# A change to a kernel

A Trainium2 kernel in raw Bass. Each change is traced through the code before it is run; then its result is given, and at the end why.

## The inputs

The reference program's inputs, by name, type and shape:

~~~text
L0_attn_x: float32 [2, 1024, 512]
L0_attn_log_decay: float32 [16]
L0_attn_Wq: float32 [512, 512]
L0_attn_Wk: float32 [512, 512]
L0_attn_Wv: float32 [512, 512]
L0_attn_Wo: float32 [512, 512]
L0_attn_Wg1: float32 [512, 32]
L0_attn_Wg2: float32 [32, 512]
L0_attn_norm_w: float32 [512]
L0_ffn_W1: float32 [2048, 512]
L0_ffn_W2: float32 [512, 2048]
L0_ffn_W3: float32 [2048, 512]
L1_attn_z: float32 [4, 512, 512]
L1_attn_W_bc: float32 [128, 512]
L1_attn_W_dt: float32 [512, 64]
L1_attn_b_dt: float32 [512]
L1_attn_A_log: float32 [512, 32]
L1_attn_D_param: float32 [512]
L1_ffn_w_gate_up: float32 [4096, 512]
L1_ffn_w_down: float32 [512, 2048]
~~~

## The kernel

This version passes the check below. Parts that the changes do not touch are left out, as marked.

~~~python
from contextlib import ExitStack
import concourse.bass as bass
from concourse import mybir
F32 = mybir.dt.float32
F32R = mybir.dt.float32r
BF16 = mybir.dt.bfloat16
I32 = mybir.dt.int32
ALU = mybir.AluOpType
ACT = mybir.ActivationFunctionType
P = 128
D = 512
KD = D // P
# ... lines 13 to 18 left out
NH, HD = 16, 32
HPT = P // HD
CH = 128
# ... lines 22 to 24 left out
EPS = 1e-5
SILU = "silu_and_others"
LOG_EXP = "natural_log_exp_and_others"
HC = 4
NC = HID // P
UNITS = NC // HC
SW = 64
NSL = D // SW
E_DIFF, E_POS, E_MASK, E_REV = (i * P for i in range(4))
EW = E_REV + 1
# ... lines 35 to 40 stand in the diff
        self.nc, self.ctx = nc, ctx
    def sb(self, name, shape, dt=F32):
        return self.ctx.enter_context(self.nc.sbuf_tensor(name, shape, dt))
    def ps(self, name, shape, dt=F32):
        return self.ctx.enter_context(self.nc.psum_tensor(name, shape, dt))
    def sem(self, name):
        return self.nc.alloc_semaphore(name)
class Joint:
# ... lines 49 to 54 stand in the diff
            q.sb("beside_first_w13", [P, KD, D])
            self.brep, self.crep = q.sb("b_rep", [P, 2, TT]), q.sb("c_rep", [P, 2, TT])
            self.delta_x = q.sb("delta_in_x_lo", [P, 2, KD, TT])
            q.sb("beside_second_w13", [P, KD, D])
            self.stack = q.sb("stack", [3 * 32, 2, P // 32, TT], BF16)
            self.silu = q.sb("v_or_silu_in_h_lo", [P, 6, TT])
            self.kT = q.sb("kT", [P, KD, TT])
        self.hi = p.sb("attn_w_hi_or_x_hi_w13", [P, 4, KD, D], F32R)
        self.lo = p.sb("attn_w_lo_or_x_lo_w13", [P, 4, KD, D], F32R)
        self.ring = p.sb("h_lo", [P, 6, TT], F32R)
        self.hc_rest, self.mean = p.sb("h_times_c_rest", [P, 3, TT]), p.sb("mean_or_rank", [P, TT])
        self.gate, self.up = p.ps("gate_or_scores", [P, TT]), p.ps("up_or_scores", [P, TT])
        self.w13 = [half[:, 2].rearrange("p (b s) t -> p b s t", b=2) for half in (self.hi, self.lo)]
        self.raw13, self.raw2, self.st13 = ([p.sem(f"{n}{b}") for b in range(2)] for n in ("raw13_in", "raw2_in", "w13_stored"))
        self.hi13, self.lo13, self.xh, self.xl = (p.sem(n) for n in ("w13_hi", "w13_lo", "norm_x_hi", "norm_x_lo"))
        self.g, self.u, self.sg = (p.sem(n) for n in ("gate_done", "up_done", "silu_done"))
def tok(t):
    return slice(t * TT, (t + 1) * TT)
def three_passes(pe, out, w_hi, w_lo, x_hi, x_lo, first, last):
    pe.matmul(out, w_hi, x_hi, start=first, stop=False)
    pe.matmul(out, w_hi, x_lo, start=False, stop=False)
    return pe.matmul(out, w_lo, x_hi, start=False, stop=last)
# ... lines 77 to 83 stand in the diff
        had = [p.sb("had_a", [P, NC, SW]), p.sb("had_b", [P, NC, SW])]
        small = p.sb("attn_small", [P, NH + KD + KD + 1])
        ldt, ldf, nw = small[:, 0:NH], small[:, NH:NH + KD], small[:, NH + KD:NH + 2 * KD]
        wg1 = p.sb("wg1", [P, KD, HD])
        wg2 = p.sb("wg2", [P, D])
        dmask = p.sb("decay_st", [P, HPT, KD, CH])
        qdec = joint.silu[:, 5].rearrange("p (m c) -> p m c", m=KD)
        kdec = p.sb("k_decay", [P, D])
        cdec = p.sb("chunk_decay", [P, KD])
        xh = p.sb("attn_x_hi", [P, KD, TT], F32R)
# ... lines 94 to 101 left out
        part = joint.silu[:, 4]
        st = p.sb("state", [P, KD, HD])
        sq = pr[:, :, :, :].rearrange("p a b c -> p a (b c)")
        og, on = sig, sq
        lsq = kd
# ... lines 107 to 114 left out
        u_ps = p.ps("u_ps", [P, KD, HD])
        proj = p.ps("proj", [P, 2, TT])
        g1_ps = o_ps[:, :, :].rearrange("p m c -> p (m c)")
        s_sm, s_early, s_const, s_aw = p.sem("attn_small_in"), p.sem("const_early_in"), p.sem("const_in"), [p.sem(f"attn_w{i}_in") for i in range(4)]
        s_x = [p.sem(f"x_in{t}") for t in range(NT)]
        s_wh, s_wl = p.sem("attn_w_hi_ready"), p.sem("attn_w_lo_ready")
# ... lines 121 to 123 left out
        s_pj = p.sem("proj_done")
        s_at, s_dt = p.sem("proj_taken_by_act"), p.sem("proj_taken_by_dve")
# ... lines 126 to 158 left out
        class Round:
# ... lines 160 to 163 left out
            def at(self, name, m=0):
                return self.base + [i for i, n in enumerate(self.items) if n == name][m]
# ... lines 166 to 182 left out
        with nc.Block() as block:
            @block.sync
            def _(sp):
# ... lines 186 to 189 left out
                def load_w(i):
                    if i >= 2:
                        sp.wait_ge(s_wl, i - 1)
                    sp.dma_start(raws[i % 2][:, :, :], aw_d[i]).then_inc(s_aw[i], 16)
                sp.dma_start(early[:, 0:EW], en).then_inc(s_early, 16)
                sp.dma_start(ldt, ld_tok).then_inc(s_early, 16)
                sp.dma_start(ldf, ld_feat).then_inc(s_early, 16)
                for k in range(KD):
                    sp.dma_start(x[:, k, 0:TT], x_dram[:, k, 0:TT]).then_inc(s_x0[k], 16)
                    sp.dma_start(raws[0][:, k, :], aw_d[0][:, k, :]).then_inc(s_w0[k], 16)
# ... lines 200 to 206 stand in the diff
                sp.dma_start(wg2[:, :], wg2_d).then_inc(s_sm, 16)
                load_w(3)
                for t in range(1, NT):
                    load_x(t)
                def store_slice(j):
                    sp.wait_ge(s_had, 2 * j + 2)
                    sp.dma_start(w2h[:, :, j * SW:(j + 1) * SW], had[1][:, :, :]).then_inc(s_w2h, 16)
                def load_blocks(blocks):
                    for i in blocks:
                        if i >= SLOTS:
# ... lines 217 to 224 left out
                for rd in ROUNDS[:NT]:
# ... lines 226 to 229 left out
                    sp.wait_ge(s_pj, rd.done("had0", 1))
# ... lines 231 to 235 left out
                    sp.wait_ge(s_pj, rd.done("had1", 1))
# ... lines 237 to 258 left out
            def _(pe):
                def body(rd):
# ... lines 261 to 266 left out
                    def project(name, w, m, hi, lo, ready=None):
                        out = bank(name, m)
                        for k in range(KD):
                            if ready is not None:
                                for sem, value in ready(k):
                                    pe.wait_ge(sem, value)
                            mm = three_passes(pe, out, aw_hi[:, w, k, m * P:(m + 1) * P],
                                              aw_lo[:, w, k, m * P:(m + 1) * P],
                                              hi[:, k, :], lo[:, k, :], k == 0, k == KD - 1)
                        mm.then_inc(s_pj, 1)
                    def mean_parts():
# ... lines 278 to 297 stand in the diff
                        for m in range(KD):
                            if rd.tail:
                                pe.wait_ge(*by_piece(m, s_sq, NT, p_sq))
                            pe.matmul(bank("norm", m), const[:, C_HEAD:C_HEAD + P], sq[:, m, :]).then_inc(s_pj, 1)
                    def outputs(ms=range(KD)):
                        for m in ms:
                            project("wo", 3, m, onh, onl, (lambda k: [(s_ol, KD * rd.prev + k + 1)]) if m == 0 else None)
                    def transform(i):
                        pe.wait_ge(s_bf, BF * (2 * t + i) + BF)
                        for half in range(2):
                            out = bank(f"had{i}", half)
                            rows = had[0][:, half * (NC // 2):(half + 1) * (NC // 2), :]
                            pe.matmul(out, const[:, C_HAD:C_HAD + P],
                                      rows.rearrange("p c d -> p (c d)")).then_inc(s_pj, 1)
                    def gate_partial_sums():
# ... lines 313 to 316 left out
                        for k in range(KD):
                            mm = pe.matmul(g1_ps[k * HD:(k + 1) * HD, :], wg1[:, k, :], x[:, k, tok(t)],
                                           tile_position=(0, k * HD))
                        mm.then_inc(s_g1p, 1)
                    def scores_of(c, heads):
# ... lines 322 to 325 left out
                        for m in range(KD):
                            for j in heads:
                                r = slice(j * HD, (j + 1) * HD)
                                mm = pe.matmul(scores[j][:, m, :], kT[r, m, cs], qT[r, m, cs])
                                if m == KD - 1:
                                    mm.then_inc(s_sc, 1)
                    def from_state(c):
# ... lines 333 to 338 left out
                        for m in range(KD):
                            for j in range(HPT):
                                r = slice(j * HD, (j + 1) * HD)
                                pe.matmul(o_ps[r, m, :], st[r, m, :], qd[r, m, cs], start=(m == 0), stop=(m == KD - 1),
                                          skip_group_check=True, tile_position=(j * HD, j * HD))
                    def state_update(c):
                        pe.wait_ge(*rd.out("kT", c))
                        for m in range(KD):
                            for j in range(HPT):
                                hs = slice((m * HPT + j) * HD, (m * HPT + j + 1) * HD)
                                mm = pe.matmul(u_ps[j * HD:(j + 1) * HD, m, :], kd[:, c, hs], v[:, c, hs],
                                               tile_position=(0, j * HD))
                        mm.then_inc(s_u, 1)
                    def from_chunk(c):
                        pe.wait_ge(s_pr, HPT * (CPT * t + c + 1))
                        for m in range(KD):
                            for j in range(HPT):
                                hs = slice((m * HPT + j) * HD, (m * HPT + j + 1) * HD)
                                mm = pe.matmul(o_ps[j * HD:(j + 1) * HD, m, :], v[:, c, hs], pr[:, j, m, :],
                                               start=False, stop=True, skip_group_check=True, tile_position=(0, j * HD))
                        mm.then_inc(s_o, 1)
                    def first_ffn_chunk(branch):
                        for k in range(KD):
# ... lines 362 to 366 left out
                            mm = three_passes(pe, (joint.gate, joint.up)[branch][:, :], ffn_w[0][:, branch, 0, ks],
                                              ffn_w[0][:, branch, 1, ks], ffn_xh[:, k], ffn_xl[:, k], k == 0, k == KD - 1)
                        mm.then_inc((joint.g, joint.u)[branch], 1)
# ... lines 370 to 373 left out
                        outputs()
                        return
                    if rd.norms_x:
                        mean_parts()
                    if not rd.first:
                        pe.wait_ge(s_xl, KD * t + 1)
                    for m in range(KD):
                        project("q", 0, m, xh, xl,
                                (lambda k: [by_piece(k, s_xl, 1, p_xl), by_piece(k, s_wl, 1, p_wl)])
                                if rd.first and m == 0 else None)
# ... lines 384 to 390 stand in the diff
                    if rd.first:
                        pe.wait_ge(s_wl, 2)
                    else:
                        norms()
                    if rd.norms_x:
                        sum_of_parts("vb", "vp")
                    for m in range(KD):
                        project("k", 1, m, xh, xl)
                    gate_partial_sums()
                    if rd.first:
                        pe.wait_ge(s_wl, 3)
                    for c in range(CPT):
                        out = bank("v", c)
                        cs = slice(c * CH, (c + 1) * CH)
                        for k in range(KD):
                            mm = three_passes(pe, out, xh[:, k, cs], xl[:, k, cs],
                                              aw_hi[:, 2, k, :], aw_lo[:, 2, k, :], k == 0, k == KD - 1)
                        mm.then_inc(s_pj, 1)
                    pe.wait_ge(s_g1, t + 1)
                    for m in range(KD):
                        pe.matmul(bank("gate", m), wg2[:, m * P:(m + 1) * P], part[:, :]).then_inc(s_pj, 1)
                    transform(1)
                    for c in range(CPT):
                        out = bank("kT", c)
                        for m in range(KD):
                            mm = pe.transpose(out[:, m * P:(m + 1) * P], kT[:, m, c * CH:(c + 1) * CH],
                                              const[:, C_ID:C_ID + P])
                        mm.then_inc(s_pj, 1)
# ... lines 419 to 433 left out
            def _(act):
# ... lines 435 to 452 left out
                def body(rd):
                    t = rd.t
                    def take(name, out, f, scale=1.0, ms=range(KD)):
                        for m in ms:
                            act.wait_ge(s_pj, rd.done(name, m))
# ... lines 458 to 462 left out
                    def take_parts(name):
                        act.wait_ge(s_pj, rd.done(name))
                        act.mul(part[:, :], rd.bank(name), float(HD) / D).then_inc(s_at, 1)
                    def squares_of_x(ks):
                        for k in ks:
                            if k == KD - 1:
                                act.wait_ge(*rd.out("mb"))
                            else:
                                act.wait_ge(s_lc, (KD - 1) * (t - 2) + k + 1)
                            if k == 0 and t > 2:
                                act.wait_ge(s_ln, KD * (t - 2))
# ... lines 474 to 480 stand in the diff
                        if rd.norms_x:
                            act.wait_ge(s_pj, rd.done("vb"))
                            act.activation(lsq[:, 0], rd.bank("vb"), ACT.Ln, bias=eps).then_inc(s_at, 1)
                        for m in range(KD):
                            act.wait_ge(*rd.out("norm", m))
                            act.activation(sq[:, m], sq[:, m], ACT.Exp, scale=-0.5).then_inc(s_sd, 1)
                        if rd.norms_x:
                            act.wait_ge(*rd.out("vb"))
                            act.activation(lsq[:, 0], lsq[:, 0], ACT.Exp, scale=-0.5).then_inc(s_lr, 1)
                    def high_of_normed():
                        act.wait_ge(s_pj, rd.base if rd.tail else rd.done("v", CPT - 1))
# ... lines 492 to 494 left out
                    def take_transformed(i):
                        for half in range(2):
                            act.wait_ge(s_pj, rd.done(f"had{i}", half))
# ... lines 498 to 502 left out
                    if not rd.first and not rd.tail:
                        blocks_high(beside_chunks(t))
                        act.wait_ge(s_pj, rd.base)
                        act.copy(xh[:, :, :], x[:, :, tok(t)]).then_inc(s_xh, 1)
# ... lines 507 to 509 left out
                    def ffn_x_high():
                        act.wait_ge(s_pj, rd.base)
                        act.wait_ge(s_ln, KD)
                        for k in range(KD):
                            act.copy(ffn_xh[:, k], x[:, k, tok(0)]).then_inc(joint.xh, 1)
# ... lines 515 to 534 left out
                    if rd.tail:
# ... lines 536 to 539 left out
                        act.preload_act_table_set(SILU)
# ... lines 541 to 566 left out
                    act.copy(part[:, :], g1_ps).then_inc(s_g1, 1)
# ... lines 568 to 585 left out
            def _(pool):
# ... lines 587 to 603 left out
                for rd in ROUNDS[:NT]:
                    if not rd.first:
                        blocks_low(beside_chunks(rd.t))
                        pool.wait_ge(s_xh, rd.t + 1)
                        for k in range(KD):
                            pool.tensor_tensor(xl[:, k], x[:, k, tok(rd.t)], xh[:, k].bitcast(F32),
# ... lines 610 to 615 left out
                for k in range(KD):
                    pool.wait_ge(joint.xh, k + 1)
                    pool.tensor_tensor(ffn_xl[:, k], x[:, k, tok(0)], ffn_xh[:, k].bitcast(F32),
# ... lines 619 to 625 left out
            def _(dve):
# ... lines 627 to 653 left out
                def body(rd):
# ... lines 655 to 661 left out
                    def centre_x():
                        dve.wait_ge(s_pj, rd.done("mb"))
                        for k in range(KD):
                            xt = x[:, k, tok(t - 2)]
                            dve.tensor_tensor(xt, xt, rd.bank("mb"), ALU.subtract)\
                               .then_inc(s_dt if k == KD - 1 else s_lc, 1)
                    def scale_x():
                        dve.wait_ge(s_lr, t - 1)
                        for k in range(KD):
                            xt = x[:, k, tok(t - 2)]
                            dve.tensor_tensor(xt, xt, lsq[:, 0], ALU.mult).then_inc(s_ln, 1)
# ... lines 673 to 676 left out
                    def add_outputs(ms=range(KD)):
                        for m in ms:
                            dve.wait_ge(s_pj, rd.done("wo", m))
                            xt = x[:, m, tok(rd.prev)]
# ... lines 681 to 695 left out
                    dve.tensor_tensor(st[:, :, :].rearrange("p m c -> p (m c)").bitcast(I32),
                                      st[:, :, :].rearrange("p m c -> p (m c)").bitcast(I32),
                                      live[:, t:t + 1].to_broadcast([P, KD * HD]),
# ... lines 699 to 707 left out
                    for c in range(CPT):
                        dve.wait_ge(s_pj, rd.done("kT", c))
# ... lines 710 to 713 left out
                    for c in range(CPT):
# ... lines 715 to 719 left out
                        for m in range(KD):
                            mm = dve.scalar_tensor_tensor(out=st[:, m], in0=st[:, m], scalar=cdec[:, m:m + 1],
                                                          in1=u_ps[:, m], op0=ALU.mult, op1=ALU.add)
                        mm.then_inc(s_st, 1)
# ... lines 724 to 740 left out
PIECES = 6 * HC
PER_PASS = UNITS * PIECES
CHUNKS = 2 * NT * NC
LAST_UNIT = 2 * NT * UNITS - 1
# ... lines 745 to 747 left out
ALONE = (UNITS, LAST_UNIT + 1)
DOWN_PIECES = [(m, part) for m in range(KD) for part in range(HC // 2)]
PIECE_AT, GATE_END, UP_END, DOWN_END = {}, {}, {}, {}
def put(tick, kind, unit, which):
    PIECE_AT[tick] = kind, unit, which
    if kind == "down":
        if which[1] == HC // 2 - 1:
            DOWN_END[unit, which[0]] = tick
    elif which % 4 == 1:
        GATE_END[HC * unit + which // 4] = tick
    elif which % 4 == 3:
        UP_END[HC * unit + which // 4] = tick
for u_ in range(LAST_UNIT + 2):
    t_ = PIECES * u_
# ... lines 762 to 764 left out
    else:
        down_at_ = [4 * m + 2 + part for m, part in DOWN_PIECES]
# ... lines 767 to 770 left out
    if u_ <= LAST_UNIT:
        for i_, pos_ in enumerate(pos for pos in range(PIECES) if pos not in down_at_):
# ... lines 773 to 776 left out
NORM_SCRATCH = (1, 1, 0, 1, 1, 0, 1, 1, 0, 0, 1, 1, 0, 0)
PASSES_BEFORE_NORM = (0, 0, 1, 2, 2, 3, 4, 4, 5, 5, 6, 6, 7, 7)
NORM_WIDE = (2, 2, 2, 2, 1, 2, 2, 1, 1, 1, 1, 2, 2, 2)
NORM_BEFORE_FFN = (None, None, 0, 1, 4, 7, 9, 11)
NORM_AFTER_SCAN = NORM_BEFORE_FFN[NT:]
NORM_BEFORE_SCAN = (2, 3, 5, 6)
NORM_AT_END = (8, 10, 12, 13)
AT_ONCE = (NORM_BEFORE_SCAN[0], NORM_AT_END[-1])
ZERO_MEAN = NORM_BEFORE_SCAN + NORM_AT_END
WITH_MEAN = [e for e in range(len(NORM_TILE)) if e not in ZERO_MEAN]
# ... lines 787 to 794 stand in the diff
SILU_UNTIL, SILU_FROM = VAR_TICK[NORM_BEFORE_SCAN[0]], SCAN_TICK + SCAN_SPAN
STATES_TICK = ((113, 114), (233, 235), (330, 332), (426, 428))
SOFT_TICK = ((108, (0,)), (114, (1, 2, 3)))
LOG_TICK = (None, 230, 331, 427)
PARTS_TICK = ((109, 123, 132, 141), (231, 240, 249, 258), (332, 342, 352, 362), (428, 436, 443, 450))
PARTS_STEPS = (0, 1, 2, 1, 3, 4, 5, 7)
PARTS_STEPS_FIRST = (0, 0, 0, 0, 0, 0, 0, 1)
PRE_TICK = (34, 58, 66, 74, 82) + tuple(126 + 22 * i for i in range(NC - 5))
def silu_stays(tick):
    return tick < SILU_UNTIL or tick >= SILU_FROM
def at_tick(ticks):
    return {tick: i for i, tick in enumerate(ticks)}
def at_tick_by_m(ticks, step=None):
    return {tick + (0 if step is None else (PARTS_STEPS if t or m else PARTS_STEPS_FIRST)[step]): (t, m)
            for t, row in enumerate(ticks) for m, tick in enumerate(row)}
# ... lines 810 to 813 left out
VAR_PARTS_AT, VAR_AT = at_tick(VAR_PARTS_TICK), at_tick(VAR_TICK)
CENTRE_AT, SQUARE_AT, SCALE_AT, FIRST_SQUARE = {}, {}, {}, {}
for e_, w_ in enumerate(NORM_WIDE):
    if e_ in ZERO_MEAN:
        squares_ = [ADD_TICK[PASS_BEFORE[e_] * UNITS + UNITS - 1, k] + 1 for k in range(KD)]
    else:
        squares_ = stretch(MEAN_TICK[e_] + 3 - w_ + (w_ == 1), w_)
        for k_, tick_ in enumerate(stretch(MEAN_TICK[e_] + 1, w_)):
            CENTRE_AT.setdefault(tick_, []).append((e_, k_))
    FIRST_SQUARE[e_] = squares_[0]
    for k_, tick_ in enumerate(squares_):
        SQUARE_AT.setdefault(tick_, []).append((e_, k_))
    for k_, tick_ in enumerate([VAR_TICK[e_]] * KD if e_ in AT_ONCE else stretch(VAR_TICK[e_] + 1, w_)):
        SCALE_AT.setdefault(tick_, []).append((e_, k_))
SCALE_TICK_END = {e: VAR_TICK[e] if e in AT_ONCE else VAR_TICK[e] + 1 + (KD - 1) // w for e, w in enumerate(NORM_WIDE)}
SPLIT_AT = {b_ + k_: (p_, k_) for p_, b_ in enumerate(SPLIT_TICK) if p_ for k_ in range(KD)}
RANK_AT = at_tick(RANK_TICK)
RANK_COPY_AT = {tick + (t > 0): t for t, tick in enumerate(RANK_TICK)}
DT_AT = at_tick_by_m(DT_TICK)
STATES_AT = at_tick_by_m(STATES_TICK)
SIZE_AT, INPUT_AT, HIGH_AT, DELTA_STORE_AT, REST_AT, MID_AT, LOW_AT, PARTS_STORE_AT = (
    at_tick_by_m(PARTS_TICK, step) for step in range(8))
SOFT_AT = {tick: (0, ms) for tick, ms in SOFT_TICK}
EXP_AT = {tick if t_ or ms == (0,) else DT_TICK[0][KD - 1]: (t_, ms) for tick, (t_, ms) in SOFT_AT.items()}
EXP_AT.update({tick + 1: (t_, (m_,)) for tick, (t_, m_) in DT_AT.items() if t_})
LOG_AT = {LOG_TICK[t_] + min(m_, 2): (t_, (2, 3) if m_ == 2 else (m_,)) for t_ in range(1, NT) for m_ in range(KD - 1)}
NORM_IN_SCAN = [e for e, tick in enumerate(VAR_TICK) if SCAN_TICK <= tick < SCAN_TICK + SCAN_SPAN - 1]
PRE_AT = at_tick(PRE_TICK)
SILU_AT, HIDDEN_AT, H_SPLIT_AT = ({tick + n: idx for idx, tick in ends.items()}
# ... lines 843 to 849 stand in the diff
W2_LOAD_AT = {}
for idx_ in range(NC, CHUNKS):
    for branch_, ends_ in enumerate((GATE_END, UP_END)):
        W13_LOAD_AT.setdefault(ends_[idx_ - 2] + 1, []).append((idx_, branch_))
for u_ in range(UNITS, LAST_UNIT + 1):
    for m_ in range(KD):
        W2_LOAD_AT.setdefault(DOWN_END[u_ - 1 - (u_ == UNITS), m_] + 1, []).append((u_, m_))
PARTS_BEFORE_NORM = [sum(low < FIRST_SQUARE[e] for low in LOW_AT) for e in range(len(NORM_TILE))]
def bank_of(name, key):
    if name == "down":
# ... lines 860 to 894 left out
def trunk_phase(nc, joint, w13a, w2a, w13x, w2b, sel_d, ysel_d, bsel_d, wall_d, wdt_d, fp_d, al_d, out):
    w2x = nc.dram_tensor("w2_split", (2, UNITS, KD, P, HC, 2, P), F32, kind="Internal").ap()
    parts_d = nc.dram_tensor("delta_x_parts", (NO, P, 3, TT), BF16, kind="Internal").ap()
    delta_d = nc.dram_tensor("delta", (NO, QB * QD, JB, TT), F32, kind="Internal").ap()
    ND, NU, NH, NC_, NR, LAG = 6, 4, 6, 7, 6, 4
    W13, RH = 2, 6
    with ExitStack() as ctx:
        p = Prog(nc, ctx)
        with ExitStack() as shared:
            q = Prog(nc, shared)
            w2_odd = q.sb("w2_odd_units", [P, KD, HC, 2, P], F32R)
# ... lines 906 to 911 left out
        w2 = p.sb("w2", [P, KD, HC, 2, P], F32R)
        hh = p.sb("h_hi", [P, RH, TT], F32R)
        rstd = p.sb("rstd", [P, TT])
        parts = p.sb("delta_x_parts_out", [P, 3, TT], BF16)
        pre = p.sb("w_presplit", [P, 3, TT])
        sel = p.sb("selectors", [3 * 32, QB, P], BF16)
        ysel = p.sb("sum_selectors", [P, QB, 32])
        wdt_bsel = p.sb("w_dt_state_selectors", [P, D])
        wall = p.sb("w_rank_b_c", [P, KD, P])
# ... lines 921 to 934 stand in the diff
        raw13 = [raw_first[:, 2 * b:2 * b + 2] for b in range(2)]
        raw2 = [hc_rest[:, b] for b in range(2)]
        gate, up = joint.gate, joint.up
# ... lines 938 to 944 stand in the diff
        s_raw2, s_st13 = joint.raw2, joint.st13
        s_raw13, s_hi13, s_lo13 = joint.raw13, joint.hi13, joint.lo13
        s_hi2, s_lo2 = (p.sem(n) for n in ("w2_hi", "w2_lo"))
        s_wm, s_wc, s_bm, s_bc2 = (p.sem(n) for n in ("w2_mean", "w2_centred", "presplit_mean", "presplit_centred"))
        s_st2 = [p.sem(f"w2_stored{u}") for u in range(UNITS)]
        s_in13 = [[p.sem(f"{n}_in{b}") for b in range(W13)] for n in ("w1", "w3")]
        s_in2 = [p.sem(f"w2_in{m}") for m in range(KD)]
        s_bl, s_bh, s_bo, s_bs = (p.sem(f"presplit_{n}") for n in ("in", "hi", "lo", "stored"))
        s_m, s_c, s_q, s_v, s_r, s_x, s_out = (p.sem(f"norm_{n}") for n in (
# ... lines 954 to 968 left out
        def w2_of(unit):
            return w2_odd if unit < UNITS and unit % 2 else w2
        def layer_tile(unit):
            return divmod(unit // UNITS, NT)
# ... lines 973 to 978 left out
        with nc.Block() as block:
            @block.sync
            def _(sp):
                def constants():
                    for place_, source in ((sel[:, :, :], sel_d), (ysel[:, :, :], ysel_d), (bsel[RK:P, :], bsel_d[RK:P]),
                                           (wall[:, :, :], wall_d), (wdt[:, :], wdt_d), (feat[:, 0:2 * KD], fp_d),
                                           (a[:, :], al_d)):
                        sp.dma_start(place_, source).then_inc(s_const, 16)
# ... lines 987 to 999 left out
                def w2_store(idx):
                    unit, c = divmod(idx, HC)
# ... lines 1002 to 1014 left out
                def w2_load(unit, m):
                    layer = unit // UNITS // NT
                    sp.wait_ge(s_y, KD * (unit - 1 - (unit == UNITS)) + m + 1)
                    if unit < 2 * UNITS:
                        sp.wait_ge(s_st2[unit - UNITS], 16 * HC)
                    if unit == UNITS:
                        sp.wait_ge(s_st2[UNITS - 2], 16 * HC)
                    if layer:
                        sp.wait_ge(s_bs, 16 * NC)
                    sp.dma_start(w2[:, m].bitcast(F32), w2x[layer, unit % UNITS, m]).then_inc(s_in2[m], 16)
# ... lines 1025 to 1028 left out
                def pre_store(c):
                    sp.wait_ge(s_bo, c + 1)
                    sp.dma_start(w2x[1, c // HC, :, :, c % HC].rearrange("m p s t -> p m (s t)"),
# ... lines 1032 to 1056 left out
                def tile_out(e):
                    t = NORM_TILE[e]
                    for k in range(KD):
                        sp.wait_ge(s_x, KD * e + k + 1)
                        sp.dma_start(out[:, k, tok(t)], x[:, k, tok(t)]).then_inc(s_out, 16)
                constants()
                for tick in range(FIRST_TICK, LAST_TICK):
# ... lines 1064 to 1074 left out
                    if tick - 3 in W2_HIGH_AT:
                        w2_store(W2_HIGH_AT[tick - 3])
# ... lines 1077 to 1100 left out
            def _(pe):
                def gate_up(unit, i, half):
                    c, branch, k = i // 4, i // 2 % 2, i % 2 * 2 + half
                    idx = HC * unit + c
                    f = unit // UNITS
# ... lines 1106 to 1111 left out
                    if unit % UNITS == 0 and c == 0 and branch == 0:
# ... lines 1113 to 1119 left out
                    mm = three_passes(pe, (gate, up)[branch][:, :], w13[idx % W13][:, branch, 0, ks],
                                      w13[idx % W13][:, branch, 1, ks], xh[:, slot, k], xl[:, slot, k], k == 0, k == KD - 1)
                    if k == KD - 1:
                        mm.then_inc((s_g, s_u)[branch], 1)
                def down(unit, m, c):
                    idx = HC * unit + c
                    if c == 0:
# ... lines 1127 to 1129 left out
                        if unit >= UNITS:
                            pe.wait_ge(s_in2[m], 16 * (unit - UNITS + 1))
                    if m == 0:
                        pe.wait_ge(s_hl, idx + 1)
                        if unit < UNITS:
                            pe.wait_ge(s_lo2, idx + 1)
                    mm = three_passes(pe, bank_for("down", (unit, m)), w2_of(unit)[:, m, c, 0], w2_of(unit)[:, m, c, 1],
                                      hh[:, idx % RH], hl[:, idx % RH], c == 0, c == HC - 1)
                    if c == HC - 1:
                        mm.then_inc(s_y, 1)
                def ffn(tick, half):
                    if tick in PIECE_AT and tick > UP_END[0]:
                        kind, unit, which = PIECE_AT[tick]
                        if kind == "down":
                            down(unit, which[0], 2 * which[1] + half)
                        else:
                            gate_up(unit, which, half)
# ... lines 1147 to 1154 stand in the diff
                        mm = pe.matmul(bank_for("mean_parts", e)[k * HD:(k + 1) * HD, :], ones[:, 0:HD], x[:, k, tok(t)],
                                       tile_position=(0, k * HD))
                    mm.then_inc(s_mp, 1)
                def mean_of(e):
                    pe.wait_ge(s_bank[bank_of("mean", e)], TURN["mean", e])
                    pe.matmul(bank_for("mean", e), ones[:, 0:P], mean[:, :]).then_inc(s_m, 1)
                def var_parts(e):
                    pe.wait_ge(s_bank[bank_of("var_parts", e)], TURN["var_parts", e])
                    for k in range(KD):
                        pe.wait_ge(s_q, KD * e + k + 1)
                        mm = pe.matmul(bank_for("var_parts", e)[k * HD:(k + 1) * HD, :], ones[:, 0:HD], squares_of(e)[:, k],
                                       tile_position=(0, k * HD))
                    mm.then_inc(s_vp, 1)
                def var_of(e):
                    pe.wait_ge(s_bank[bank_of("var", e)], TURN["var", e])
                    pe.matmul(bank_for("var", e), ones[:, 0:P], rstd[:, :]).then_inc(s_v, 1)
                def rank_of(t, half):
                    if half == 0:
                        pe.wait_ge(s_const, 112)
                        pe.wait_ge(s_bank[0], TURN["rank", t])
                    for k in range(2 * half, 2 * half + 2):
                        pe.wait_ge(s_x, KD * NORM_BEFORE_SCAN[t] + k + 1)
                        mm = pe.matmul(bank[:, :], wall[:, k, :], x[:, k, tok(t)], start=(k == 0), stop=(k == KD - 1))
                    if half:
                        mm.then_inc(s_rm, 1)
# ... lines 1180 to 1208 left out
                def sum_states(quad):
# ... lines 1210 to 1214 left out
                    for j in range(JB):
                        mm = pe.matmul(yb[j * 32:(j + 1) * 32, :], ysel[:, r, :], hc[(s + j) % NC_],
                                       start=(r == 0), stop=(r == QB - 1), skip_group_check=True,
                                       tile_position=(0, j * 32))
                    mm.then_inc(s_ys, 1)
# ... lines 1220 to 1225 left out
                        spread_input(s + 2)
                    bank_turn(tick, 0)
                    ffn(tick, 0)
                    if 0 <= s and s % 2 == 0 and s + 2 < STEPS:
                        spread_input(s + 2)
                    bank_turn(tick, 1)
                    if s >= LAG and (s - LAG) % JB == JB - 1 and s - LAG < STEPS:
                        sum_states((s - LAG) // JB)
                    ffn(tick, 1)
            @block.scalar
# ... lines 1236 to 1244 stand in the diff
                    act.wait_ge(s_raw13[idx % 2], 16 * (idx // 2 + 1))
                    if idx >= W13:
                        act.wait_ge(s_u, idx - W13 + 1)
                        act.wait_ge(s_st13[idx % W13], 16 * (idx // W13))
                    act.copy(w13[idx % W13][:, :, 0], raw13[idx % 2]).then_inc(s_hi13, 1)
                def w2_high(idx):
                    act.wait_ge(s_raw2[idx % 2], 16 * (idx // 2 + 1))
                    raw, mean_of_row = raw2[idx % 2].rearrange("p (m t) -> p m t", m=KD), wmean[:, idx % 2:idx % 2 + 1]
                    unit, c = divmod(idx, HC)
                    if unit >= 2:
                        act.wait_ge(s_y, KD * (unit - 1))
                        act.wait_ge(s_st2[unit - 2], 16 * HC)
# ... lines 1257 to 1272 left out
                def silu(idx, alone):
                    if not alone:
                        act.preload_act_table_set(SILU)
                    act.wait_ge(s_g, idx + 1)
                    if idx >= RH:
                        act.wait_ge(s_y, KD * ((idx - RH) // HC + 1))
                    act.activation(sg[:, idx % RH], gate[:, :], ACT.Silu).then_inc(s_sg, 1)
                    if not alone:
                        act.preload_act_table_set(LOG_EXP)
# ... lines 1282 to 1284 left out
                def mean_parts(e):
# ... lines 1286 to 1288 left out
                    act.mul(mean[:, :], bank_for("mean_parts", e), HD / D).then_inc(s_bank[bank_of("mean_parts", e)], 1)
# ... lines 1290 to 1292 left out
                def var_parts(e):
                    act.wait_ge(s_vp, e + 1)
                    if e:
                        act.wait_ge(s_x, KD * e)
                    act.mul(rstd[:, :], bank_for("var_parts", e), HD / D).then_inc(s_bank[bank_of("var_parts", e)], 1)
                def inverse_root(e, between_silus):
                    if between_silus:
                        act.preload_act_table_set(LOG_EXP)
                    act.wait_ge(s_v, e + 1)
# ... lines 1302 to 1307 stand in the diff
                    if e in ZERO_MEAN:
                        act.wait_ge(*taken("down", (PASS_BEFORE[e] * UNITS + UNITS - 1, k)))
                    else:
                        act.wait_ge(s_c, KD * WITH_MEAN.index(e) + k + 1)
                    if k == 0 and e:
                        act.wait_ge(s_v, e)
                        act.wait_ge(s_u, NC * PASSES_BEFORE_NORM[e])
                        act.wait_ge(s_p3, PARTS_BEFORE_NORM[e])
                    act.activation(squares_of(e)[:, k], x[:, k, tok(NORM_TILE[e])], ACT.Square).then_inc(s_q, 1)
                def x_high(f, k):
# ... lines 1318 to 1324 left out
                    act.copy(xh[:, f % 2, k], x[:, k, tok(f % NT)]).then_inc(s_xh, 1)
# ... lines 1326 to 1339 left out
                def soft_exp(t, ms):
                    n, part = KD * t + ms[-1] + 1, soft_of(t)[:, ms[0]:ms[-1] + 1]
                    act.wait_ge(s_ab, n)
                    act.activation(part, part, ACT.Exp, scale=-1.0).then_inc(s_ex, len(ms))
                def soft_log(t, ms):
                    n, part = KD * t + ms[-1] + 1, soft_of(t)[:, ms[0]:ms[-1] + 1]
                    act.wait_ge(s_ex, n)
                    act.activation(part, part, ACT.Ln, bias=1.0).then_inc(s_so, len(ms))
                def log_only(t, ms):
                    n, part = KD * t + ms[-1] + 1, soft_of(t)[:, ms[0]:ms[-1] + 1]
                    act.wait_ge(s_ex, n)
                    act.activation(part, part, ACT.Ln, bias=1.0).then_inc(s_so, len(ms))
# ... lines 1352 to 1371 left out
                act.preload_act_table_set(SILU)
                for tick in range(FIRST_TICK, LAST_TICK):
                    s = step_at(tick)
                    if tick > FIRST_TICK and silu_stays(tick) != silu_stays(tick - 1):
                        act.preload_act_table_set(SILU if silu_stays(tick) else LOG_EXP)
# ... lines 1377 to 1400 left out
                        dt_take(*DT_AT[tick])
                    if tick == PARTS_TICK[0][0]:
                        part_mid(0, 0)
                    if tick in SILU_AT and SILU_AT[tick]:
                        silu(SILU_AT[tick], silu_stays(tick))
                    if tick in H_SPLIT_AT:
                        h_high(H_SPLIT_AT[tick])
                    if s >= 4 and s % 2 == 0 and s - 4 < STEPS and keeps(s - 4):
                        carry(s - 4)
                    for e, k in SQUARE_AT.get(tick, ()):
# ... lines 1411 to 1418 stand in the diff
                        soft_exp(*EXP_AT[tick])
                    if tick in SOFT_AT:
                        soft_log(*SOFT_AT[tick])
                    if tick in LOG_AT:
                        log_only(*LOG_AT[tick])
                    if tick in HIGH_AT and tick > PARTS_TICK[0][0]:
                        part_high(*HIGH_AT[tick])
                    if tick in MID_AT and tick > PARTS_TICK[0][0]:
                        part_mid(*MID_AT[tick])
                    if tick - 5 in PRE_AT:
# ... lines 1429 to 1432 left out
            def _(dve):
# ... lines 1434 to 1437 left out
                def add(unit, m):
                    xt = x[:, m, tok(layer_tile(unit)[1])]
# ... lines 1440 to 1442 left out
                def centre(e, k):
                    xt = x[:, k, tok(NORM_TILE[e])]
# ... lines 1445 to 1447 left out
                def scale(e, k):
                    xt = x[:, k, tok(NORM_TILE[e])]
# ... lines 1450 to 1456 left out
                def step_input(t, m):
                    dve.wait_ge(s_de, KD * t + m + 1)
                    dve.tensor_tensor(soft_of(t)[:, m], delta_of(t)[:, m], x[:, m, tok(t)], ALU.mult).then_inc(s_du, 1)
# ... lines 1460 to 1477 left out
                    else:
                        initial = 0.0
                    dve.tensor_tensor_scan(hs[:, s % NH], da[:, s % ND], uu[:, s % NU], initial,
                                           ALU.mult, ALU.add).then_inc(s_hs, 1)
                def leave(o):
                    m = o % KD
                    xt = x[:, m, tok(tile_of(o))]
                    if o == 0:
                        dve.wait_ge(s_keep, 1)
# ... lines 1487 to 1494 stand in the diff
                        scan(s)
                    if 0 <= s + 1 < STEPS and s % 2 == 1:
                        inject((s + 1) // 2)
                    if tick in HIDDEN_AT:
                        hidden(HIDDEN_AT[tick])
                    if tick in ADD_AT:
                        add(*ADD_AT[tick])
                    if SPO <= s < STEPS and s % SPO == LAG + 1 or s == STEPS + LAG:
                        leave(s // SPO - 1)
# ... lines 1504 to 1513 left out
                    if tick == 30:
                        dve.wait_ge(s_const, 112)
                        dve.tensor_scalar(keep, dskip, 1.0, None, ALU.add).then_inc(s_keep, 1)
            @block.gpsimd
            def _(pool):
# ... lines 1519 to 1522 left out
                def w2_low(idx):
                    pool.wait_ge(s_hi2, idx + 1)
                    unit, c = divmod(idx, HC)
# ... lines 1526 to 1534 left out
                def x_low(f, k):
# ... lines 1536 to 1538 left out
                    pool.tensor_tensor(xl[:, f % 2, k], x[:, k, tok(f % NT)],
# ... lines 1540 to 1547 left out
                def centre(e, k):
                    xt = x[:, k, tok(NORM_TILE[e])]
# ... lines 1550 to 1552 left out
                def scale(e, k):
                    xt = x[:, k, tok(NORM_TILE[e])]
# ... lines 1555 to 1562 left out
                def step_input(t, m):
                    pool.wait_ge(s_de, KD * t + m + 1)
                    pool.wait_ge(s_du, KD * t + m)
                    pool.tensor_tensor(soft_of(t)[:, m], delta_of(t)[:, m], x[:, m, tok(t)], ALU.mult).then_inc(s_du, 1)
# ... lines 1567 to 1574 left out
                for tick in range(FIRST_TICK, LAST_TICK):
# ... lines 1576 to 1597 left out
                    if tick - 1 in W2_HIGH_AT:
                        w2_low(W2_HIGH_AT[tick - 1])
# ... lines 1600 to 1605 left out
def program(nc, x_d, en, cn, w2n, aw, ld_tok, ld_feat, ld_cols, wg1_d, wg2_d, nw_d, w13a, sel_d, ysel_d, bsel_d,
# ... lines 1607 to 1609 left out
    with ExitStack() as ctx:
        p = Prog(nc, ctx)
        joint = Joint(p)
        attention_phase(nc, joint, w13a, en, cn, w13b, w13x, x_d, aw, ld_tok, ld_feat, ld_cols, wg1_d, wg2_d, nw_d, w2n, w2h)
        trunk_phase(nc, joint, w13a, w2h, w13x, w2b, sel_d, ysel_d, bsel_d, wall_d, wdt_d, fp_d, al_d, out)
def kernel(**inputs):
# ... lines 1616 to 1627 left out
    const, early = np.zeros((P, CW), f), np.zeros((P, EW), f)
    const[:, C_ID:C_ID + P] = np.eye(P)
    const[:, C_HEAD:C_HEAD + P] = (i[:, None] // HD == i[None] // HD) / HD
    had = np.ones((1, 1))
    while len(had) < P:
        had = np.block([[had, had], [had, -had]])
    const[:, C_HAD:C_HAD + P] = had
    early[:, E_DIFF:E_DIFF + P] = np.maximum(i[None] - i[:, None], 0)
    early[:, E_MASK:E_MASK + P] = i[None] >= i[:, None]
    const[:, C_SUM:C_SUM + P] = 1.0 / HD
    early[:, E_POS:E_POS + P] = i[None] + 1
    early[:, E_REV] = CH - 1 - i
    const[:, C_EPS] = EPS
# ... lines 1641 to 1653 left out
    arrays = {
        "x_t": rows(n["L0_attn_x"].reshape(TOK, D).T),
        "const_early": early,
        "const": const,
# ... lines 1658 to 1661 left out
        "ld_feat": np.ascontiguousarray(np.repeat(ld, HD).reshape(KD, P).T),
        "ld_cols": np.ascontiguousarray(np.broadcast_to(np.repeat(ld, HD), (P, D))),
# ... lines 1664 to 1685 left out
~~~

## The check

Each version is built for the chip and then run in the instruction-level simulator with its race detector on. The run must end, and the outputs must be finite and agree with the reference within bounds. A version can fail by a data race, a semaphore race, a deadlock, NaN or inf, wrong values, a read of memory that it has not written, or a refusal by the build. The simulator fills memory that was never written with NaN and refuses most reads of bytes that still belong to an earlier tile.

## Change 1, to the kernel above

~~~diff
--- before.py
+++ after.py
@@ -35,6 +35,7 @@
 C_ID, C_HEAD, C_HAD, C_SUM = (i * P for i in range(4))
 C_EPS = 4 * P
 CW = C_EPS + 1
+S_EPS = C_EPS - C_SUM
 SLOTS = 3
 class Prog:
     def __init__(self, nc, ctx):
@@ -49,6 +50,7 @@
     def __init__(self, p):
         self.x = p.sb("x", [P, KD, TOK])
         self.first = p.sb("q_or_raw_or_h_times_c", [P, KD, TT])
+        self.ones = p.sb("sum_weights_eps", [P, CW - C_SUM])
         with ExitStack() as same_memory:
             q = Prog(p.nc, same_memory)
             self.soft_x = q.sb("soft_in_x_hi", [P, 2, KD, TT])
@@ -77,7 +79,7 @@
 def attention_phase(nc, joint, w13a, en, cn, w13b, w13x, x_dram, aw_d, ld_tok, ld_feat, ld_cols, wg1_d, wg2_d, nw_d, w2n, w2h):
     with ExitStack() as ctx:
         p = Prog(nc, ctx)
-        const = p.sb("const", [P, CW])
+        const, ones = p.sb("const", [P, C_SUM]), joint.ones
         pre = p.sb("w_presplit_hi_lo", [P, SLOTS, 2, TT])
         early = pre[:, SLOTS - 1].rearrange("p a t -> p (a t)")
         x, qT, aw_hi, aw_lo = joint.x, joint.first, joint.hi, joint.lo
@@ -200,7 +202,8 @@
                 load_slice(0)
                 load_w(1)
                 sp.dma_start(kdec[:, :], ld_cols).then_inc(s_kd, 16)
-                sp.dma_start(const[:, :], cn).then_inc(s_const, 16)
+                sp.dma_start(const[:, :], cn[:, 0:C_SUM]).then_inc(s_const, 16)
+                sp.dma_start(ones[:, :], cn[:, C_SUM:CW]).then_inc(s_const, 16)
                 load_w(2)
                 sp.dma_start(nw, nw_d).then_inc(s_sm, 16)
                 sp.dma_start(wg1[:, :, :], wg1_d).then_inc(s_sm, 16)
@@ -278,20 +281,20 @@
                         out = bank("mp")
                         pe.wait_ge(*ROUNDS[rd.prev].out("wo", KD - 1))
                         for k in range(KD):
-                            mm = pe.matmul(out[k * HD:(k + 1) * HD, :], const[:, C_SUM:C_SUM + HD], x[:, k, tok(t - 2)],
+                            mm = pe.matmul(out[k * HD:(k + 1) * HD, :], ones[:, 0:HD], x[:, k, tok(t - 2)],
                                            tile_position=(0, k * HD))
                         mm.then_inc(s_pj, 1)
                     def square_parts():
                         out = bank("vp")
                         for k in range(KD):
                             pe.wait_ge(s_lq, KD * (t - 2) + k + 1)
-                            mm = pe.matmul(out[k * HD:(k + 1) * HD, :], const[:, C_SUM:C_SUM + HD], lsq[:, k],
+                            mm = pe.matmul(out[k * HD:(k + 1) * HD, :], ones[:, 0:HD], lsq[:, k],
                                            tile_position=(0, k * HD))
                         mm.then_inc(s_pj, 1)
                     def sum_of_parts(name, parts):
                         out = bank(name)
                         pe.wait_ge(*rd.out(parts))
-                        pe.matmul(out, const[:, C_SUM:C_SUM + P], part[:, :]).then_inc(s_pj, 1)
+                        pe.matmul(out, ones[:, 0:P], part[:, :]).then_inc(s_pj, 1)
                     def norms():
                         if not rd.tail:
                             pe.wait_ge(s_sq, t)
@@ -384,7 +387,7 @@
                         if m == 1 and rd.norms_x:
                             sum_of_parts("mb", "mp")
                     if rd.first:
-                        pe.wait_ge(s_const, 16)
+                        pe.wait_ge(s_const, 32)
                     transform(0)
                     if rd.norms_x:
                         square_parts()
@@ -474,7 +477,7 @@
                             act.activation(lsq[:, k], x[:, k, tok(t - 2)], ACT.Square).then_inc(s_lq, 1)
                     def head_rstd():
                         act.preload_act_table_set(LOG_EXP)
-                        eps = const[:, C_EPS:C_EPS + 1]
+                        eps = ones[:, S_EPS:S_EPS + 1]
                         for m in range(KD):
                             act.wait_ge(s_pj, rd.done("norm", m))
                             act.activation(sq[:, m], rd.bank("norm", m), ACT.Ln, bias=eps).then_inc(s_at, 1)
@@ -787,8 +790,8 @@
 PASS_BEFORE = {e: p for es, first in ((NORM_BEFORE_SCAN, 0), (NORM_AT_END, NT)) for p, e in enumerate(es, first)}
 MEAN_PARTS_TICK = {0: 8, 1: 41, 4: 269, 7: 449, 9: 537, 11: 660}
 MEAN_TICK = {0: 11, 1: 43, 4: 273, 7: 453, 9: 541, 11: 660}
-VAR_PARTS_TICK = (16, 48, 105, 210, 281, 306, 402, 461, 498, 549, 594, 663, 690, 777)
-VAR_TICK = (19, 53, 105, 212, 283, 308, 404, 465, 500, 551, 596, 663, 692, 777)
+VAR_PARTS_TICK = (18, 48, 105, 210, 281, 306, 402, 461, 498, 549, 594, 663, 690, 777)
+VAR_TICK = (20, 53, 105, 212, 283, 308, 404, 465, 500, 551, 596, 663, 692, 777)
 SPLIT_TICK = (FIRST_TICK, 84, 163, 282, 374, 469, 556, 665)
 RANK_TICK = (106, 215, 312, 408)
 DT_TICK = ((107, 109, 111, 112), (216, 221, 225, 229), (317, 321, 325, 329), (413, 417, 421, 425))
@@ -843,7 +846,7 @@
                                   for ends, n in ((GATE_END, 1), (UP_END, 1), (UP_END, 2)))
 W13_HIGH_AT = {UP_END[idx - 2] + 1: idx for idx in range(2, NC)}
 RAW13_AT = {tick + 2: idx + 2 for tick, idx in W13_HIGH_AT.items() if idx + 2 < NC}
-W2_HIGH_AT = {PIECES * u + tick: HC * u + c for u in range(UNITS) for c, tick in enumerate((1, 4, 9, 12) if u else (3, 9, 13, 18))}
+W2_HIGH_AT = {PIECES * u + tick: HC * u + c for u in range(UNITS) for c, tick in enumerate((1, 4, 9, 12) if u else (11, 14, 17, 20))}
 RAW2_AT = {tick + 2: idx + 2 for tick, idx in W2_HIGH_AT.items() if idx + 2 < NC}
 W13_STORE_AT = {tick + 3: idx for tick, idx in W13_HIGH_AT.items()}
 W13_LOAD_AT = {}
@@ -921,14 +924,14 @@
         wdt, bsel = wdt_bsel[0:RK, :], wdt_bsel[:, 0:P]
         feat = p.sb("scan_feat", [P, 3 * KD])
         a = p.sb("a_neg", [P, KD * SPO])
-        ones = p.sb("sum_weights_eps", [P, P + 1])
+        ones = joint.ones
         stk = joint.stack
         dring = p.sb("delta_on_states", [P, NR, TT])
         pre_hl = pre[:, 1:3].rearrange("p a t -> p (a t)").rearrange("p (m s t) -> p m s t", m=KD, s=2)
         pre_raw = pre[:, 0].rearrange("p (m t) -> p m t", m=KD)
         last = p.sb("h_last", [P, KD * SPO])
         wmean = p.sb("minus_w_mean", [P, 3])
-        eps = ones[:, P:P + 1]
+        eps = ones[:, S_EPS:S_EPS + 1]
         bdt, dskip, keep = feat[:, 0:KD], feat[:, KD:2 * KD], feat[:, 2 * KD:3 * KD]
         rbc = mean
         hc = [raw_first[:, i] for i in range(KD)] + [hc_rest[:, i] for i in range(NC_ - KD)]
@@ -938,7 +941,7 @@
         bank = p.ps("y_or_aux", [P, TT])
         uu = p.ps("du_spread_in_d_b", [P, NU, TT])
         yb = p.ps("scan_y", [P, TT])
-        s_const, s_a, s_cm, s_keep = (p.sem(n) for n in ("scan_const_in", "a_ready", "sum_weights_ready", "keep_ready"))
+        s_const, s_a, s_keep = (p.sem(n) for n in ("scan_const_in", "a_ready", "keep_ready"))
         s_g, s_u, s_sg = joint.g, joint.u, joint.sg
         s_h, s_hh, s_hl, s_y = (p.sem(n) for n in ("h_done", "h_hi", "h_lo", "y_done"))
         s_bank = [p.sem(f"bank_taken{b}") for b in range(4)]
@@ -1147,8 +1150,6 @@
                 def mean_parts(e):
                     t = NORM_TILE[e]
                     pe.wait_ge(s_bank[bank_of("mean_parts", e)], TURN["mean_parts", e])
-                    if e == 0:
-                        pe.wait_ge(s_cm, 2)
                     if e in NORM_AFTER_SCAN:
                         pe.wait_ge(s_yo, KD * (t + 1))
                     for k in range(KD):
@@ -1236,9 +1237,7 @@
             def _(act):
                 def a_neg():
                     act.wait_ge(s_const, 112)
-                    act.preload_act_table_set(LOG_EXP)
                     act.activation(a[:, :], a[:, :], ACT.Exp).then_inc(s_a, 1)
-                    act.preload_act_table_set(SILU)
                     act.wait_ge(s_a, 1)
                     act.mul(a[:, :], a[:, :], -1.0).then_inc(s_a, 1)
                 def w13_high(idx):
@@ -1302,6 +1301,8 @@
                     act.activation(rstd[:, :], bank_for("var", e), ACT.Ln, bias=eps).then_inc(s_bank[bank_of("var", e)], 1)
                     act.wait_ge(*taken("var", e))
                     act.activation(rstd[:, :], rstd[:, :], ACT.Exp, scale=-0.5).then_inc(s_r, 1)
+                    if e == 0:
+                        a_neg()
                     if between_silus:
                         act.preload_act_table_set(SILU)
                 def square(e, k):
@@ -1411,8 +1412,6 @@
                         square(e, k)
                     if tick in SPLIT_AT:
                         x_high(*SPLIT_AT[tick])
-                    if tick == 9:
-                        a_neg()
                     if tick in W2_HIGH_AT:
                         w2_high(W2_HIGH_AT[tick])
                     if tick in EXP_AT:
@@ -1487,8 +1486,6 @@
                     dve.wait_ge(s_ys, QB * (o + 1))
                     dve.scalar_tensor_tensor(out=xt, in0=xt, scalar=keep[:, m:m + 1], in1=yb[:, :],
                                              op0=ALU.mult, op1=ALU.add).then_inc(s_yo, 1)
-                dve.memset(ones[:, 0:P], 1.0 / HD).then_inc(s_cm, 1)
-                dve.memset(eps, EPS).then_inc(s_cm, 1)
                 for tick in range(FIRST_TICK, LAST_TICK):
                     s = step_at(tick)
                     if 0 <= s < STEPS:
~~~

### Trace

1. Hunks in order.
- `S_EPS = C_EPS - C_SUM` is a new constant.
- `Joint` gains `ones`, `[P, CW - C_SUM]`, placed before `same_memory`.
- `const` shrinks to `[P, C_SUM]`, and `ones` names the joint buffer.
- One constant DMA becomes two, both on `s_const`.
- Three PE sums read `ones`, the PE wait becomes 32, and `head_rstd` takes eps from `ones`.
- `VAR_PARTS_TICK[0]` goes 16 to 18 and `VAR_TICK[0]` 19 to 20. The unit-0 row of `W2_HIGH_AT` goes (3,9,13,18) to (11,14,17,20).
- The trunk's own `ones`, its two DVE memsets, `s_cm` and the PE wait `s_cm, 2` go away. `eps` is sliced at `S_EPS`.
- `a_neg` loses two table preloads and moves from tick 9 into `inverse_root(0)`.

2. Shapes. `C_SUM` is 384, `C_EPS` 512, `CW` 513 and `S_EPS` 128. `ones` holds 129 floats. `cn[:, 0:384]` matches `const`, and `cn[:, 384:513]` matches `ones`. The host writes `const[:, C_SUM:C_SUM + P] = 1.0 / HD` and `const[:, C_EPS] = EPS`, so columns 0..127 are 1/32 and column 128 is 1e-5. The removed memsets wrote the same values. The remaining printed uses of `const` are `C_HAD`, `C_HEAD` and `C_ID`, all below 384.

3. Space. The attention phase held 2052 bytes per partition and now holds 1536 + 516 = 2052. The trunk held 516 and still holds 516. `ones` lies ahead of both the nested `same_memory` buffers and `hi`/`lo`, so all of these shift together and the intended overlays keep their relation. Can an overlay land on `ones`? No: it is allocated ahead of those buffers and stays allocated in the outer context throughout both phases. The shift keeps fp32 and bf16 starts aligned.

4. Constant arrival. Each DMA adds 16. The Trainium skill's DMA page warns that engine completions of two DMAs on one semaphore mix, so 16 would prove nothing about either. PE's wait is `pe.wait_ge(s_const, 32)`, the full sum, so both have landed. It stands before `transform(0)` in the first round. The rounds that execute `mean_parts` read `x[:, k, tok(t - 2)]`, so t is at least 2, and `norms()` in round 1 is also later on PE. Other waits on attention's `s_const`, if any, are in left-out lines; none is printed.

5. Attention eps on ACT. `act.wait_ge(s_pj, rd.done("norm", m))` precedes the `Ln`. PE reaches that norm matmul only after its wait for 32, so the `ones` DMA is ordered before ACT's bias read. The `vb` activation is gated by `s_pj` in the same way.

6. Trunk reads of `ones`. PE passed `s_const` 32 in attention round 0, and its trunk matmuls follow on the same queue. ACT's eps read follows `act.wait_ge(s_v, e + 1)`, a count PE raises after that. No engine writes `ones` again: both memsets are removed, and no attention line uses it as an output. The read is therefore of written bytes on either engine.

7. Did `s_cm` carry another order? DVE raised it after its attention work, so PE was also held behind DVE's last `add_outputs`, before reading x tile 2 and writing an auxiliary PSUM bank that may once have been `proj`. Tile 2's outputs are added in round 3. PE then writes four more `wo` results in the tail through `bank("wo", m)`, whose reuse waits are left out. The last tail adds have no printed PE wait.
Is the phase change itself a fence? Each phase is its own `nc.Block()`. Trunk `constants()` issues `sp.dma_start(place_, source)` with no wait into `sel`, `ysel` and others, which reuse attention's freed SBUF. The removed `dve.memset(ones...)` likewise stood on freed memory with no wait. Those lines fit only a block end that orders the engines, or closing waits in left-out lines. The exact mechanism is not printed, so this remains the principal uncertainty rather than a shown race.

8. `a_neg`. At e = 0 the tick is 20. `SILU_UNTIL` is `VAR_TICK[2]` = 105, so `silu_stays(20)` is true. Assuming the left-out call passes that state as the other calls do, LOG_EXP is loaded, `Ln` and `Exp` run, then `a_neg` runs `Exp` under the same set, and SILU returns afterwards. `a_neg` waits `s_const` 112, which is 7 DMAs times 16, issued before SP's tick loop. Its own `act.wait_ge(s_a, 1)` follows the increment on the same queue. `s_r` is raised before `a_neg`, so the scale does not depend on it. The scan, the consumer of `a`, starts around tick 105 or later. No other ACT line writes `a` in print.

9. Norm 0. Squares come from `stretch(12, 2)`: ticks 12, 12, 13, 13. PE sums parts at 18, and ACT scales them into `rstd`. PE runs `var` at 20, ACT takes it at 20, and scaling runs at 21, 21, 22, 22. Norm 2 has both parts and variance at tick 105, so a zero gap is serviceable by the loop order; a gap of two is looser. `rstd` is rewritten only after `act.wait_ge(s_x, KD * e)` and squares only after `s_v, e`. The next mean parts are at 41. Tile 2 is split at 163, well after 22. Whatever bank is chosen, down pieces of unit 0 belong to the following 24 ticks; the `TURN` computation is left out but derives from these tables.

10. W2 conversion, unit 0.
- ACT high at 11, 14, 17, 20.
- Pool low (`tick - 1`) at 12, 15, 18, 21.
- SP store (`tick - 3`) at 14, 17, 20, 23.
- Raw reload: idx 2 at 13, 3 at 16, 4 at 19, 5 at 22.

ACT high(2) at 17 uses the load of SP tick 13, whose slot 0 was freed by ticks 11 and 12. High(3) at 20 uses the load of tick 16, freed by 14 and 15. High(4) at 24 + 1 = 25 uses the load of 19, and high(5) at 28 that of 22. No new tick collides: 20 is followed by 25. Every wait points to an earlier tick, so no cycle forms between ACT, Pool and SP.

11. Does `down` need w2 earlier? `down(0, 0, c)` waits `s_lo2, idx + 1`. Unit 0's downs fall in the next unit's ticks, 26 and 27 by `4 * m + 2 + part`. Pool's low(3) is at 21, so a margin of five ticks remains. At tick 20 ACT holds both `inverse_root(0)` and `w2_high(3)`. The first needs PE `var_of` at 20, which needs only ACT's earlier `var_parts`. Of the two, Pool's tick 21 waits only for `w2_high(3)`. No mutual wait arises.

12. Weighing. Values, sizes, waits and the retimed chains all close on printed lines. The riskiest new access is PE's trunk `mean_parts(0)` without `s_cm`. Its weight read is closed by `pe.wait_ge(s_const, 32)`, while its order against the last attention adds rests on the block boundary. The forecast is that the version should pass, with a race at that boundary as the main remaining risk.

Verdict before the run: it passes the check (chance of passing: 84 in 100).

### Result

The version passed the check. It also gave the right result on a Trainium2 chip.

## Why change 1 passed

A near version failed with a data race:

~~~text
RaceCondition: Single-core race (core 0)
WRITE(v_or_silu_in_h_lo) without proper synchronization with prior op WRITE(attn_w_lo_or_x_lo_w13) which is DVE instruction #15, but this WRITE is only synchronized with DVE instructions through #14.
Prior Instruction I-3236 : DVE TensorTensor wait:S[attn_w_hi_ready]>=4 out=[dt.float32r@attn_w_lo_or_x_lo_w13_set+6144:[[8192, 128], [1, 2048]]] in=[dt.float32@probs_set:[[2048, 128], [1, 2048]], dt.float32@attn_w_hi_or_x_hi_w13_set+6144:[[8192, 128], [1, 2048]]] op=AluOpType.subtract  update:S[attn_w_lo_ready]++1
[cut]
~~~

From that version to this one:

~~~diff
--- before.py
+++ after.py
@@ -51,4 +51,5 @@
         self.x = p.sb("x", [P, KD, TOK])
         self.first = p.sb("q_or_raw_or_h_times_c", [P, KD, TT])
+        self.ones = p.sb("sum_weights_eps", [P, CW - C_SUM])
         with ExitStack() as same_memory:
             q = Prog(p.nc, same_memory)
@@ -61,5 +62,4 @@
             self.silu = q.sb("v_or_silu_in_h_lo", [P, 6, TT])
             self.kT = q.sb("kT", [P, KD, TT])
-        self.ones = p.sb("sum_weights_eps", [P, CW - C_SUM])
         self.hi = p.sb("attn_w_hi_or_x_hi_w13", [P, 4, KD, D], F32R)
         self.lo = p.sb("attn_w_lo_or_x_lo_w13", [P, 4, KD, D], F32R)
~~~

The easiest break is the position of `self.ones`. The buffers made on `same_memory` are released when that block ends, so `self.hi` and `self.lo` take the same addresses. Taking `TT` as 512, `soft_x` to `crep` fill 32768 bytes, as `hi` does, and `delta_x`, the second filler and `stack` fill 32768, as `lo` does. So `silu` starts where `lo` ends and lies on `ring`.

`self.ones = p.sb("sum_weights_eps", [P, CW - C_SUM])` before the block moves both sets by the same number of bytes and keeps them aligned. In the near version it stands after the block: `hi`, `lo` and the buffers allocated after them move while the `same_memory` set stays, the end of `lo` lies on the start of `silu`, and `ones` lies on the start of `soft_x`. The message shows this. DVE I-3236 writes `attn_w_lo_or_x_lo_w13` from element 6144, 2048 elements, so up to its end at 8192; an unordered write of `v_or_silu_in_h_lo` meets it. The second instruction is cut; likely it fills `v` or other data at the front of `silu`.

The rule comes from the code: overlays made by releasing a stack agree only while both sets hold the same bytes ahead of the buffers that are to coincide; in the near version `ones`, allocated between release and reuse with nothing to match it in the first set, breaks that. The other moved reads hold too: PE passes `pe.wait_ge(s_const, 32)` before it uses `ones`.

The trace in hindsight. The forecast was right. Step 3 decided it: `ones` is placed ahead of the nested buffers and `hi`/`lo`, "so all of these shift together". It did not add up the overlay; the sum is 32768 bytes for each half, and it confirms the step.

Step 11 is false in "a margin of five ticks": `low(3)` runs at 21 and c = 3 is read in part 1, at tick 27, so six.

Step 7 leaned on an inferred fence between blocks, step 8 on an unseen call and scan start, steps 9 to 11 on left-out bank turns, `stretch` and calls. The pass settles in the simulator that the removed `s_cm` wait was not needed for order, and the chip run gave right values.

To carry over. When a buffer is added beside allocations that reuse a released stack's addresses, check whether it stands before the first set or between release and reuse, and add up both sets in bytes to see which named buffers then coincide.
